# A change to a kernel

A Trainium2 kernel in raw Bass. Each change is traced through the code before it is run; then its result is given, and at the end why.

## The inputs

The reference program's inputs, by name, type and shape:

~~~text
dense_ctx: float32 [512, 16]
ids: int32 [512, 26]
tbl_0: float32 [12500, 32]
tbl_1: float32 [12500, 32]
tbl_2: float32 [1000, 32]
tbl_3: float32 [125000, 32]
tbl_4: float32 [12500, 32]
tbl_5: float32 [125000, 32]
tbl_6: float32 [1000, 32]
tbl_7: float32 [1000, 32]
tbl_8: float32 [12500, 32]
tbl_9: float32 [1000, 32]
tbl_10: float32 [1250, 32]
tbl_11: float32 [12500, 32]
tbl_12: float32 [125000, 32]
tbl_13: float32 [125000, 32]
tbl_14: float32 [1250, 32]
tbl_15: float32 [125000, 32]
tbl_16: float32 [1000, 32]
tbl_17: float32 [12500, 32]
tbl_18: float32 [1250, 32]
tbl_19: float32 [125000, 32]
tbl_20: float32 [12500, 32]
tbl_21: float32 [1250, 32]
tbl_22: float32 [125000, 32]
tbl_23: float32 [1250, 32]
tbl_24: float32 [1250, 32]
tbl_25: float32 [1250, 32]
W_top1: float32 [272, 512]
b_top1: float32 [512]
W_top2: float32 [512, 256]
b_top2: float32 [256]
W_top3: float32 [256, 1]
L0_rec_W1: float32 [128, 26, 26]
L0_rec_b1: float32 [128]
L0_rec_W2: float32 [128, 128, 26]
L0_rec_b2: float32 [128]
~~~

## The kernel

This version passes the check below. Parts that the changes do not touch are left out, as marked.

~~~python
from contextlib import ExitStack
import numpy as np
import concourse.bass as bass
from concourse import mybir
F32 = mybir.dt.float32
I32 = mybir.dt.int32
ALU = mybir.AluOpType
ACT = mybir.ActivationFunctionType
P = 128
EMB = 32
FIELDS = 26
HALF = FIELDS // 2
SHIFTS = HALF // 2 + 1
WRAP = SHIFTS - 1
HPAIR = HALF * SHIFTS
PAIRS = 2 * HPAIR + 1
C1 = PAIRS - P
C, D = (0, 5), (5, 6)
JLOW = 11
def inside(group, first):
    f0, size = group
    rows = []
    for d in range(size):
        rows.append((first, f0, d, size - d))
        first += size - d
    return rows
PC = inside(C, HPAIR)
PD = inside(D, PC[-1][0] + 1)
PONE = PD[-1][0] + 1
PCD = PONE + 1
# ... lines 31 to 33 left out
ONE = FIELDS
JW = FIELDS + 1
J1 = JW - JLOW
H = 128
BATCH = 512
TILES = BATCH // P
QUADS = 4
GROUPS = P // QUADS
GSTEP = 8
STEPS = GROUPS // GSTEP
GBANK = 4
NBANK = GBANK * QUADS
NSTEP = GSTEP * QUADS
GPROD = 4
PRODS = GROUPS // GPROD
COL_A = P + 64
COL_B = COL_A + HALF
PCOLS = COL_B + HALF + WRAP
M1 = 64 + HALF
CROSS = HALF * HALF
GRAM = J1 // 2
GSLOTS = 4
BANDS = [(64, 0, 4, 0), (96, 4, 4, 0), (0, 8, 3, 1), (32, 11, 2, 1)]
K1 = 96 + HALF
ORDER = [2, 6, 7, 9, 0, 1, 3, 4, 5, 8, 10, 11, 12, 16, 23, 24, 25, 13, 14, 15, 17, 18, 19, 20, 21, 22]
PARTS = [(0, 13, COL_A, 4), (13, 23, COL_B, 17), (23, 26, COL_B + 10, 23)]
LATE_PART = 2
BURST = 3
SMALL = [0, 1, 2, 3, 13, 14, 15, 16]
CHUNKS = [8, 8, 8, 8, 8, 10, 10, 10]
MAXC = max(CHUNKS)
SPLACE = [EMB * sum(CHUNKS[:e]) for e in range(len(SMALL) + 1)]
PICKS = [(0, 2), (2, 4), (4, 5), (5, 6), (6, 7), (7, 8)]
CROWS = P
CBITS = 7
NEEDS = [2, 6, 6]
WARM = 16
FILL = 16
D_CTX = 16
N_TOP1 = 512
N_TOP2 = 256
MT1 = N_TOP1 // P
MT2 = N_TOP2 // P
RING = [0, 1, 2, 3, 4, 5]
SETUP = [("fold", j, 2) for j in range(0, FIELDS, 2)]
SETUP += [("ctA", x, min(3, HALF - x)) for x in range(0, HALF, 3)]
SETUP += [("ctB", x, min(3, HALF - x)) for x in range(0, HALF, 3)]
SETUP += [("v0", j, min(4, FIELDS - j)) for j in range(HALF, FIELDS, 4)]
SETUP += [("v1", x, min(4, J1 - 1 - x)) for x in range(0, J1 - 1, 4)]
SETUP += [("v0", j, min(4, HALF - j)) for j in range(0, HALF, 4)]
DONE = {kind: q + 1 for q, (kind, first, n) in enumerate(SETUP)}
FOLDS = DONE["fold"]
HIGH = DONE["ctB"] + 4
HOME = [RING[q % len(RING)] for q in range(DONE["ctB"])] + [0, 1, 2, 0] + [3, 4, 5, 7] + [0, 1, 2, 0]
FREE = [max([p + 1 for p in range(q) if HOME[p] == HOME[q]], default=0) for q in range(len(SETUP))]
BEHIND = {6: 0, 8: 1, FOLDS - 1: 2, FOLDS: 3, FOLDS + 1: 4, FOLDS + 2: 5}
def dlrm_tower(nc, io, tables, out):
    with ExitStack() as ctx:
        def sb(name, shape, dt=F32):
            return ctx.enter_context(nc.sbuf_tensor(name, shape, dt))
        def sem(name):
            return ctx.enter_context(nc.semaphore(name))
        w1p = sb("w1p", [P, 2, PAIRS + 2 * CROSS])
        w1t = sb("w1t", [P, 2, 1 + GSLOTS, H])
        w2t = sb("w2t", [P, FIELDS, H])
        wt1 = sb("wt1", [P, 2, N_TOP1])
        wt1c = sb("wt1c", [D_CTX, N_TOP1])
        wt2 = sb("wt2", [P, MT1, N_TOP2])
        vec = sb("vec", [P, 9])
        dctx = sb("dctx", [D_CTX, BATCH])
        ident = sb("ident", [P, P])
        quad = sb("quad", [P, QUADS])
        b2x32 = sb("b2x32", [P, 1])
        w1s = sb("w1s", [P, PAIRS + 2 * CROSS])
        z1w = sb("z1w", [P, 1 + GSLOTS, H])
# ... lines 109 to 111 left out
        v1 = sb("v1", [P, GRAM, H])
        idx = sb("idx", [P, TILES, FIELDS], I32)
        idb = sb("idb", [P, TILES, len(SMALL) * P], I32)
# ... lines 115 to 127 left out
        t0 = sb("t0", [P, JW, P])
        t1 = sb("t1", [P, GRAM + GSLOTS, P])
        z = [sb(f"z{i}", [P, P]) for i in range(2)]
        h1 = sb("h1", [P, MT1, P])
        ones = h1[:, 0, :]
        h2 = sb("h2", [P, MT2, P])
        y = sb("y", [1, BATCH])
        bank = [ctx.enter_context(nc.psum_tensor(f"bank{i}", [P, 512], F32)) for i in range(8)]
        Z1, Z2 = bank[2], bank[1]
        L1 = [bank[3], bank[4], bank[5], bank[0]]
        L2, L3 = bank[1:3], bank[3]
        factor = bank[6][:, 0:GROUPS * HALF].rearrange("p (g f) -> p g f", f=HALF)
        def home(q):
            return bank[HOME[q]]
        def arrive(t, pick):
            return bank[6 + pick % 2] if t == 0 else bank[7]
        s_idx = [sem(f"s_idx{i}") for i in range(2)]
        s_got = [[sem(f"s_got{t}_{part}") for part in range(3)] for t in range(TILES)]
        s_w1p, s_w1t, s_vec, s_wt, s_small = (sem(n) for n in ("s_w1p", "s_w1t", "s_vec", "s_wt", "s_small"))
        s_idb = [sem(f"s_idb{i}") for i in range(2)]
        s_w2 = [sem(f"s_w2{i}") for i in range(2)]
        s_iota = sem("s_iota")
        s_oh = sem("s_oh")
        s_ch = sem("s_ch")
        s_em = sem("s_em")
        s_pick = sem("s_pick")
        s_sum = sem("s_sum")
        s_diag = sem("s_diag")
        s_late = sem("s_late")
        s_ident = sem("s_ident")
        s_w1s = sem("s_w1s")
        s_z1w = sem("s_z1w")
        s_pad = sem("s_pad")
        s_dv = sem("s_dv")
        s_cross = sem("s_cross")
        s_su = sem("s_su")
        s_sf = sem("s_sf")
# ... lines 165 to 168 left out
        s_pb = sem("s_pb")
        s_m0 = sem("s_m0")
        s_m1 = sem("s_m1")
        s_e0 = sem("s_e0")
        s_e1 = sem("s_e1")
        s_eg = sem("s_eg")
# ... lines 175 to 180 left out
        s_l2 = sem("s_l2")
        s_h2 = sem("s_h2")
        s_l3 = sem("s_l3")
        s_y = sem("s_y")
        s_out = sem("s_out")
        block = ctx.enter_context(nc.Block())
        @block.sync
        def _(sp):
            sp.dma_start(idx[:, 0, :], io["ids"][:, 0, :]).then_inc(s_idx[0], 16)
            sp.dma_start(w1p[:], io["w1p"]).then_inc(s_w1p, 16)
            sp.dma_start(w2t[:, 0:HALF, :], io["w2t"][:, 0:HALF, :]).then_inc(s_w2[0], 16)
            sp.dma_start(small[:], io["small"]).then_inc(s_small, 16)
            sp.dma_start(wt1[:], io["W_top1"][0:2 * H, :].rearrange("(c p) n -> p c n", p=P)).then_inc(s_wt, 16)
            sp.dma_start(wt1c[:], io["W_top1"][2 * H:2 * H + D_CTX, :]).then_inc(s_wt, 16)
            sp.dma_start(wt2[:], io["W_top2"].rearrange("(c p) n -> p c n", p=P)).then_inc(s_wt, 16)
            sp.wait_ge(s_y, TILES)
            sp.dma_start(out.rearrange("(o b) c -> o (b c)", o=1), y[:]).then_inc(s_out, 16)
            sp.wait_ge(s_out, 16)
        @block.gpsimd
        def _(pool):
            nc.gpsimd.memset(ones, 1.0).then_inc(s_ident, 1)
            pool.wait_ge(s_ident, 1)
            nc.gpsimd.affine_select(out=ident[:], in_=ones, compare_op=ALU.is_equal, fill=0.0, base=0,
                                    pattern=[[-1, P]], channel_multiplier=1).then_inc(s_ident, 1)
            nc.gpsimd.iota(place_of[:], pattern=[[0, 1]], base=0, channel_multiplier=1).then_inc(s_iota, 1)
            nc.gpsimd.iota(chunk_no[:], pattern=[[1, MAXC]], base=0, channel_multiplier=0).then_inc(s_iota, 1)
            for t in range(TILES):
                if t < 2:
                    pool.wait_ge(s_idx[t], 16)
                for part, (_, f1, _, g0) in enumerate(PARTS):
                    for f in range(g0, f1):
                        if f > g0 and (f - g0) % BURST == 0:
                            pool.wait_ge(s_got[t][part], 16 * (f - g0))
                        pool.indirect_dma_start(
                            rows[t][:, f, :], None, tables[f],
                            bass.IndirectOffsetOnAxis(ap=idx[:, t, f:f + 1], axis=0)).then_inc(s_got[t][part], 16)
                    pool.wait_ge(s_got[t][part], 16 * (f1 - g0))
        @block.tensor
        def _(pe):
            pe.wait_ge(s_ident, 2)
            for _ in range(WARM):
                nc.tensor.matmul(bank[7][:, 0:P], ident[:], ident[:], start=True, stop=True)
            def look_up(t, pick):
                e0, e1 = PICKS[pick]
                ps = arrive(t, pick)
                if pick == 0:
                    pe.wait_ge(s_oh, t + 1)
                if t == 0:
                    if pick == 0:
                        pe.wait_ge(s_small, 16)
                    if pick >= 2:
                        pe.wait_ge(s_pick, pick - 1)
                else:
                    pe.wait_ge(s_pick, t * len(PICKS) + pick)
                for e in range(e0, e1):
                    c = slice(SPLACE[e] - SPLACE[e0], SPLACE[e + 1] - SPLACE[e0])
                    mm = nc.tensor.matmul(ps[:, c], onehot[:, t % 2, e * P:(e + 1) * P],
                                          small[:, SPLACE[e]:SPLACE[e + 1]], start=True, stop=True)
                mm.then_inc(s_em, 1)
            def make(q):
                kind, x0, n = SETUP[q]
                ps = home(q)
                if FREE[q]:
                    pe.wait_ge(s_sf, FREE[q])
                if kind == "fold":
                    if x0 == 0:
                        pe.wait_ge(s_w1s, 1)
                        pe.wait_ge(s_w2[0], 16)
                    if x0 + n > HALF:
                        pe.wait_ge(s_w2[1], 16)
                    for i in range(n):
                        mm = nc.tensor.matmul(ps[:, i * PAIRS:(i + 1) * PAIRS], w2t[:, x0 + i, :], w1s[:, 0:PAIRS],
                                              start=True, stop=True)
                elif kind in ("ctA", "ctB"):
                    lo, c0 = (0, PAIRS) if kind == "ctA" else (HALF, PAIRS + CROSS)
                    for i in range(n):
                        mm = nc.tensor.matmul(ps[:, i * CROSS:(i + 1) * CROSS], w2t[:, lo + x0 + i, :],
                                              w1s[:, c0:c0 + CROSS], start=True, stop=True)
                elif kind == "v0":
                    if x0 in (0, HALF):
                        pe.wait_ge(s_cross, 2 if x0 else 3)
                    for i in range(n):
                        mm = nc.tensor.transpose(ps[:, i * H:(i + 1) * H], folded[:, x0 + i, 0:P], ident[:])
                elif kind == "v1":
                    if HOME[q] == 7:
                        pe.wait_ge(s_pick, len(PICKS))
                    for i in range(n):
                        mm = nc.tensor.transpose(ps[0:C1, i * H:(i + 1) * H], folded[:, JLOW + x0 + i, P:PAIRS], ident[:])
                mm.then_inc(s_su, 1)
            def step(t, s):
                b0 = 3 * (s % 2)
                if s == 0:
                    pe.wait_ge(s_pa, t + 1)
                    pe.wait_ge(s_diag, (t + 1) * LATE_PART)
                    pe.wait_ge(s_late, t + 1)
                if s == 1:
                    if t:
                        pe.wait_ge(s_y, t)
                    else:
                        pe.wait_ge(s_sf, DONE["v1"])
                if s >= 2:
                    pe.wait_ge(s_e0, t * STEPS + s - 1)
                for g in range(GSTEP):
                    G = s * GSTEP + g
                    if G % GPROD == 0:
                        pe.wait_ge(s_pb, t * PRODS + G // GPROD + 1)
                    m0 = bank[b0 + g // GBANK][:].rearrange("p (g r j) -> p g r j", g=GBANK, r=QUADS)
                    mm = nc.tensor.matmul(m0[:, g % GBANK, :, 0:JW], prod[:, G, 0:P], diag[:, G, :, :], start=True, stop=True)
                mm.then_inc(s_m0, 1)
                if s >= 2:
                    pe.wait_ge(s_e1, t * STEPS + s - 1)
                    pe.wait_ge(s_eg, t * STEPS + s - 1)
                for g in range(GSTEP):
                    G = s * GSTEP + g
                    m1 = bank[b0 + 2][0:M1, :].rearrange("p (g r j) -> p g r j", g=GSTEP, r=QUADS)
                    mm = nc.tensor.matmul(m1[:, g], prod[:, G, P:P + M1], diag[:, G, :, JLOW:], start=True, stop=True)
                mm.then_inc(s_m1, 1)
            def z2_low(j0, j1):
                for j in range(j0, j1):
                    nc.tensor.matmul(Z2[:, 0:P], v0[:, j, :], t0[:, j, :], start=j == 0, stop=False)
            def z2_high(t):
                for j in range(HALF, FIELDS):
                    nc.tensor.matmul(Z2[:, 0:P], v0[:, j, :], t0[:, j, :], start=False, stop=False)
                pe.wait_ge(s_e1, (t + 1) * STEPS)
                for x in range(GRAM):
                    k = slice(0, C1 if x == GRAM - 1 else 64 + C1)
                    mm = nc.tensor.matmul(Z2[:, 0:P], v1[k, x, :], t1[k, x, :], start=False, stop=x == GRAM - 1)
                mm.then_inc(s_z2, 1)
            def z1():
                nc.tensor.matmul(Z1[:, 0:P], z1w[:, 0, :], t0[:, ONE, :], start=True, stop=False)
                for x in range(GSLOTS):
                    mm = nc.tensor.matmul(Z1[:, 0:P], z1w[0:K1, 1 + x, :], t1[0:K1, GRAM + x, :], start=False,
                                          stop=x == GSLOTS - 1)
                mm.then_inc(s_z1, 1)
            def chunk(m):
                return slice(m * P, (m + 1) * P)
            def layer1(t):
                for m in range(MT1):
                    if m == MT1 - 1:
                        pe.wait_ge(s_z2s, t + 1)
                    nc.tensor.matmul(L1[m][:, 0:P], wt1c[:, chunk(m)], dctx[:, t * P:(t + 1) * P], start=True, stop=False)
                for m in range(MT1):
                    nc.tensor.matmul(L1[m][:, 0:P], wt1[:, 1, chunk(m)], z[1][:], start=False, stop=False)
                pe.wait_ge(s_z1s, t + 1)
                for m in range(MT1):
                    mm = nc.tensor.matmul(L1[m][:, 0:P], wt1[:, 0, chunk(m)], z[0][:], start=False, stop=True)
                    mm.then_inc(s_l1, 1)
            def layer2(t):
                for c in range(MT1):
                    pe.wait_ge(s_h1, t * MT1 + c + 1)
                    for m in range(MT2):
                        mm = nc.tensor.matmul(L2[m][:, 0:P], wt2[:, c, chunk(m)], h1[:, c, :], start=c == 0,
                                              stop=c == MT1 - 1)
                        if c == MT1 - 1:
                            mm.then_inc(s_l2, 1)
            def layer3(t):
                for c in range(MT2):
                    pe.wait_ge(s_h2, t * MT2 + c + 1)
                    mm = nc.tensor.matmul(L3[0:1, 0:P], vec[:, 7 + c:8 + c], h2[:, c, :], start=c == 0, stop=c == MT2 - 1)
                mm.then_inc(s_l3, 1)
            for q in range(DONE["ctB"]):
                make(q)
                if q in BEHIND:
                    look_up(0, BEHIND[q])
            pe.wait_ge(s_sf, FREE[DONE["ctB"]])
            for _ in range(FILL):
                nc.tensor.matmul(bank[0][:, 0:P], ident[:], ident[:], start=True, stop=True)
            for q in range(DONE["ctB"], DONE["v1"]):
                make(q)
            pe.wait_ge(s_sf, HIGH)
            pe.wait_ge(s_pad, 1)
            for t in range(TILES):
                more = t < TILES - 1
                for s in range(STEPS):
                    step(t, s)
                    if more:
                        if s == 0 and t == 0:
                            pe.wait_ge(s_sf, DONE["v1"])
                        look_up(t + 1, s)
                if t == 0:
                    pe.wait_ge(s_e0, STEPS - 1)
                    pe.wait_ge(s_e1, STEPS - 1)
                    pe.wait_ge(s_eg, STEPS - 1)
                    for q in range(DONE["v1"], len(SETUP)):
                        make(q)
                    pe.wait_ge(s_sf, len(SETUP))
                    pe.wait_ge(s_vec, 32)
                    pe.wait_ge(s_wt, 48)
                pe.wait_ge(s_e0, (t + 1) * STEPS)
                z2_low(0, 6)
                if more:
                    look_up(t + 1, 4)
                z2_low(6, HALF)
                if more:
                    look_up(t + 1, 5)
                z2_high(t)
                if t == 0:
                    pe.wait_ge(s_z1w, 1)
                pe.wait_ge(s_eg, (t + 1) * STEPS)
                z1()
                layer1(t)
                layer2(t)
                layer3(t)
        @block.scalar
        def _(act):
            act.dma_start(idb[:, 0, :], on_all(io["idt"], 0, 1)).then_inc(s_idb[0], 16)
            act.dma_start(w2t[:, HALF:FIELDS, :], io["w2t"][:, HALF:FIELDS, :]).then_inc(s_w2[1], 16)
            act.dma_start(idx[:, 1:TILES, :], io["ids"][:, 1:TILES, :]).then_inc(s_idx[1], 16)
            act.dma_start(vec[:], io["vec"]).then_inc(s_vec, 16)
            act.dma_start(w1t[:], io["w1t"]).then_inc(s_w1t, 16)
            act.dma_start(dctx[:], io["dctx"]).then_inc(s_vec, 16)
            act.dma_start(idb[:, 1:TILES, :].rearrange("p t n -> p (t n)"),
                          on_all(io["idt"], 1, TILES - 1)).then_inc(s_idb[1], 16)
            def take(q):
                kind, x0, n = SETUP[q]
                ps = home(q)
                act.wait_ge(s_su, q + 1)
                if kind == "fold":
                    ins = nc.scalar.copy(folded[:, x0:x0 + n, :],
                                         ps[:, 0:n * PAIRS].rearrange("p (j q) -> p j q", q=PAIRS))
                elif kind in ("ctA", "ctB"):
                    ins = nc.scalar.copy(ct[kind == "ctB"][:, x0:x0 + n, :, :].rearrange("p x b a -> p (x b a)"),
                                         ps[:, 0:n * CROSS])
                elif kind == "v0":
                    ins = nc.scalar.copy(v0[:, x0:x0 + n, :], ps[:, 0:n * H].rearrange("p (j h) -> p j h", h=H))
                elif kind == "v1":
                    if x0 == 0:
                        act.wait_ge(s_pad, 1)
                    src = ps[0:C1, 0:n * H].rearrange("p (j h) -> p j h", h=H)
                    slot = x0 // 2
                    ins = nc.scalar.copy(v1[0:C1, slot:slot + (n + 1) // 2, :], src[:, 0:n:2, :])
                    if n > 1:
                        ins = nc.scalar.copy(v1[64:64 + C1, slot:slot + n // 2, :], src[:, 1:n:2, :])
                ins.then_inc(s_sf, 1)
            def evict(t):
                for s in range(STEPS):
                    b0 = 3 * (s % 2)
                    act.wait_ge(s_m0, t * STEPS + s + 1)
                    if s == 0 and t:
                        act.wait_ge(s_z1, t)
                    n0 = s * NSTEP
                    for b in range(GSTEP // GBANK):
                        src = bank[b0 + b][:].rearrange("p (n j) -> p j n", n=NBANK)[:, 0:JW]
                        n = n0 + b * NBANK
                        ins = nc.scalar.copy(t0[:, :, n:n + NBANK], src)
                    ins.then_inc(s_e0, 1)
                    act.wait_ge(s_m1, t * STEPS + s + 1)
                    def low(p0, p, slots, js):
                        src = bank[b0 + 2][0:p, :].rearrange("p (n j) -> p j n", n=NSTEP)[:, js]
                        dst = t1[p0:p0 + p, slots, n0:n0 + NSTEP]
                        return nc.scalar.copy(dst, src)
                    low(0, C1, slice(0, GRAM), slice(0, J1, 2))
                    low(64, C1, slice(0, GRAM - 1), slice(1, J1 - 1, 2))
                    low(0, C1, slice(GRAM, GRAM + 1), slice(J1 - 1, J1)).then_inc(s_e1, 1)
            def spread(t, part, rs=range(QUADS)):
                f0, f1, col, _ = PARTS[part]
                if rs[0] == 0:
                    act.wait_ge(s_turn[part], t + 1)
                for r in rs:
                    ins = nc.scalar.activation(diag[:, :, r, f0:f1], prod[:, :, col:col + f1 - f0], ACT.Identity,
                                               scale=quad[:, r:r + 1])
                if rs[-1] == QUADS - 1:
                    ins.then_inc(s_diag, 1)
            def relu1(t):
                for m in range(MT1):
                    act.wait_ge(s_l1, t * MT1 + m + 1)
                    nc.scalar.activation(h1[:, m, :], L1[m][:, 0:P], ACT.Relu, bias=vec[:, 1 + m:2 + m]).then_inc(s_h1, 1)
            def relu2(t):
                for m in range(MT2):
                    act.wait_ge(s_l2, t * MT2 + m + 1)
                    nc.scalar.activation(h2[:, m, :], L2[m][:, 0:P], ACT.Relu, bias=vec[:, 5 + m:6 + m]).then_inc(s_h2, 1)
            def copy_y(t):
                act.wait_ge(s_l3, t + 1)
                nc.scalar.copy(y[0:1, t * P:(t + 1) * P].rearrange("p (r g) -> p r g", r=QUADS),
                               L3[0:1, 0:P].rearrange("p (g r) -> p r g", r=QUADS)).then_inc(s_y, 1)
            for q in range(DONE["ctB"]):
                take(q)
            spread(0, 0)
            for q in range(DONE["ctB"], HIGH):
                take(q)
            spread(0, 1)
            for q in range(HIGH, DONE["v1"]):
                take(q)
            for t in range(TILES):
                evict(t)
                if t == 0:
                    for q in range(DONE["v1"], len(SETUP)):
                        take(q)
                    act.wait_ge(s_vec, 32)
                if t < TILES - 1:
                    spread(t + 1, 0)
                act.wait_ge(s_z2, t + 1)
                nc.scalar.activation(z[1][:], Z2[:, 0:P], ACT.Identity, bias=b2x32[:, 0:1]).then_inc(s_z2s, 1)
                act.wait_ge(s_z1, t + 1)
                nc.scalar.copy(z[0][:], Z1[:, 0:P]).then_inc(s_z1s, 1)
                relu1(t)
                if t < TILES - 1:
                    spread(t + 1, 1, range(0, 3))
                relu2(t)
                if t < TILES - 1:
                    spread(t + 1, 1, range(3, QUADS))
                copy_y(t)
        @block.vector
        def _(dve):
            chain = [0]
            def link(ins):
                chain[0] += 1
                ins.then_inc(s_dv, 1)
            def linked():
                dve.wait_ge(s_dv, chain[0])
            link(nc.vector.memset(prod[:, :, PAIRS:COL_A], 0.0))
            link(nc.vector.memset(prod[:, :, PONE], 1.0))
            link(nc.vector.memset(quad[:], 0.0))
            link(nc.vector.memset(diag[:, :, :, PARTS[LATE_PART][0]:JW], 0.0))
            link(nc.vector.memset(v1[32:64, :, :], 0.0))
            linked()
            for r in range(QUADS):
                nc.vector.memset(quad[32 * r:32 * r + 32, r:r + 1], 1.0)
                link(nc.vector.memset(diag[32 * r:32 * r + 32, :, r, ONE], 1.0))
            def one_hot(t):
                if t < 2:
                    dve.wait_ge(s_idb[t], 16)
                link(nc.vector.tensor_scalar(idb[:, t, :], idb[:, t, :], CROWS - 1, None, ALU.bitwise_and))
                linked()
                nc.vector.tensor_scalar(onehot[:, t % 2, :], idb[:, t, :], placef_of[:, 0:1], None,
                                        ALU.is_equal).then_inc(s_oh, 1)
            dve.wait_ge(s_iota, 2)
            link(nc.vector.tensor_copy(placef_of[:], place_of[:]))
            link(nc.vector.tensor_copy(chunkf[:], chunk_no[:]))
            linked()
            dve.wait_ge(s_w1p, 16)
            nc.vector.tensor_tensor(w1s[:], w1p[:, 0, :], w1p[:, 1, :], ALU.add).then_inc(s_w1s, 1)
            one_hot(0)
            dve.wait_ge(s_idx[0], 16)
            dve.wait_ge(s_idx[1], 16)
            link(nc.vector.tensor_scalar(part_of[:], idx[:], CBITS, None, ALU.logical_shift_right))
            linked()
            link(nc.vector.tensor_copy(partf[:], part_of[:]))
            linked()
            for e0, f0 in ((0, 0), (4, HALF)):
                ins = nc.vector.tensor_tensor(chosen[:, :, e0:e0 + 4, :],
                                              with_dims(partf[:, 0, f0:f0 + 1], (FIELDS, TILES), (1, 4), (0, MAXC)),
                                              with_dims(chunkf[:], (0, TILES), (0, 4), (1, MAXC)), ALU.is_equal)
            ins.then_inc(s_ch, 1)
            link(nc.vector.memset(t1[:, GRAM:GRAM + GSLOTS, :], 0.0))
            link(nc.vector.memset(t1[32:64, 0:GRAM, :], 0.0))
            dve.wait_ge(s_vec, 32)
            nc.vector.tensor_scalar(b2x32[:], vec[:, 0:1], float(EMB), None, ALU.mult).then_inc(s_pad, 1)
            dve.wait_ge(s_w1t, 16)
            nc.vector.tensor_tensor(z1w[:], w1t[:, 0, :, :], w1t[:, 1, :, :], ALU.add).then_inc(s_z1w, 1)
            def pick(t, i):
                e0, e1 = PICKS[i]
                n, cs = e1 - e0, CHUNKS[e0]
                width = n * EMB * cs
                if t == 0 and i == 0:
                    dve.wait_ge(s_ch, 1)
                dve.wait_ge(s_em, t * len(PICKS) + i + 1)
                if t or i:
                    dve.wait_ge(s_sum, t * len(PICKS) + i)
                nc.vector.tensor_tensor(
                    picked[:, 0:width].rearrange("p (f k c) -> p f k c", f=n, c=cs),
                    arrive(t, i)[:, 0:width].rearrange("p (f k c) -> p f k c", f=n, c=cs),
                    with_dims(chosen[:, t, e0, 0:1], (MAXC, n), (0, EMB), (1, cs)), ALU.mult).then_inc(s_pick, 1)
                dve.wait_ge(s_pick, t * len(PICKS) + i + 1)
                nc.vector.tensor_reduce(rows[t][:, SMALL[e0]:SMALL[e0] + n, :],
                                        picked[:, 0:width].rearrange("p (f k c) -> p f k c", f=n, c=cs),
                                        mybir.AxisListType.X, ALU.add).then_inc(s_sum, 1)
            def fields_in(t, part):
                f0, f1, col, g0 = PARTS[part]
                n = f1 - f0
                dve.wait_ge(s_got[t][part], 16 * (f1 - g0))
                dve.wait_ge(s_sum, t * len(PICKS) + NEEDS[part])
                nc.vector.transpose(prod[:, :, col:col + n].rearrange("p g f -> p f g"),
                                    rows[t][:, f0:f1, :]).then_inc(s_turn[part], 1)
                dve.wait_ge(s_turn[part], t + 1)
                if part == 1:
                    dve.wait_ge(s_pa, t + 1)
                first = f0 % HALF
                nc.vector.tensor_copy(factor[:, :, first:first + n], prod[:, :, col:col + n]).then_inc(s_fac, 1)
                if part == LATE_PART:
                    for r in range(QUADS):
                        q = slice(32 * r, 32 * r + 32)
                        ins = nc.vector.tensor_copy(diag[q, :, r, f0:f1], prod[q, :, col:col + n])
                    ins.then_inc(s_late, 1)
            def half_a(t):
                if t:
                    dve.wait_ge(s_m1, t * STEPS)
                fields_in(t, 0)
                dve.wait_ge(s_fac, t * len(PARTS) + 1)
                products_a(nc.vector, prod, factor).then_inc(s_pa, 1)
            def half_b(t):
                fields_in(t, 1)
                nc.vector.tensor_copy(prod[:, :, COL_B + HALF:COL_B + HALF + WRAP],
                                      prod[:, :, COL_B:COL_B + WRAP]).then_inc(s_dup, 1)
                fields_in(t, 2)
                dve.wait_ge(s_dup, t + 1)
                dve.wait_ge(s_fac, (t + 1) * len(PARTS))
                for s in range(PRODS):
                    products_b(nc.vector, prod, factor, s * GPROD, GPROD).then_inc(s_pb, 1)
            def bands(t, s):
                if t and s == 0:
                    dve.wait_ge(s_z1, t)
                m1 = bank[3 * (s % 2) + 2]
                dve.wait_ge(s_m1, t * STEPS + s + 1)
                n = slice(s * NSTEP, (s + 1) * NSTEP)
                for p0, b, nb, slot in BANDS:
                    ins = nc.vector.tensor_copy(
                        t1[p0:p0 + HALF, GRAM + slot:GRAM + slot + nb, n],
                        m1[64:64 + HALF, :].rearrange(
                            "p (n j) -> p j n", n=NSTEP)[:, HALF - JLOW + b:HALF - JLOW + b + nb])
                ins.then_inc(s_eg, 1)
            def add(terms, second, last):
                if second:
                    linked()
                for dest, *term in terms:
                    if term[second] is not None:
                        ins = nc.vector.tensor_tensor(dest, dest, term[second], ALU.add)
                if last:
                    ins.then_inc(s_cross, 1)
                else:
                    link(ins)
            linked()
            for i in range(len(PICKS)):
                pick(0, i)
            half_a(0)
            dve.wait_ge(s_sf, DONE["fold"])
            low = low_terms(folded)
            add(low, 0, False)
            add(low, 1, True)
            dve.wait_ge(s_sf, DONE["ctA"])
            cross = cross_a(folded, ct[0])
            add(cross, 0, False)
            add(cross, 1, True)
            half_b(0)
            dve.wait_ge(s_sf, DONE["ctB"])
            cross = cross_b(folded, ct[1])
            for t in range(TILES):
                more = t < TILES - 1
                if more:
                    one_hot(t + 1)
                for s in range(STEPS):
                    bands(t, s)
                    if more:
                        pick(t + 1, s)
                    if t == 0 and s < 2:
                        add(cross, s, s == 1)
                if more:
                    for i in range(STEPS, len(PICKS)):
                        pick(t + 1, i)
                    half_a(t + 1)
                    half_b(t + 1)
def on_all(ids, t, n):
    return bass.AP(tensor=ids.tensor, offset=ids.offset + t * len(SMALL) * P, ap=[[0, P], [1, n * len(SMALL) * P]])
def with_dims(ap, *dims):
    return bass.AP(tensor=ap.tensor, offset=ap.offset, ap=[list(ap.ap[0])] + [list(d) for d in dims])
def weight(folded, j, pair, *dims):
    return with_dims(folded[:, j, pair:pair + 1], *[(dj * PAIRS + dp, n) for dj, dp, n in dims])
def low_terms(folded):
    terms = []
    nd = D[1]
    for col, o, d, n in PC:
        terms.append((weight(folded, D[0], col, (1, 0, nd), (0, 1, n)),
                      weight(folded, o + d, PCD + o * nd, (0, 1, nd), (1, nd, n)),
                      weight(folded, o, PCD + (o + d) * nd, (0, 1, nd), (1, nd, n)) if d else None))
    for col, o, d, n in PD:
        terms.append((weight(folded, 0, col, (1, 0, C[1]), (0, 1, n)),
                      weight(folded, o + d, PCD, (0, nd, C[1]), (1, 1, n)),
                      weight(folded, o, PCD + d, (0, nd, C[1]), (1, 1, n)) if d else None))
    e_src = (0, P12 - P11, 2)
    e_dst = (1, 0, 2)
    for col, o, d, n in PC + PD:
        terms.append((weight(folded, JLOW, col, e_dst, (0, 1, n)),
                      weight(folded, o + d, P11 + o, e_src, (1, 1, n)),
                      weight(folded, o, P11 + o + d, e_src, (1, 1, n)) if d else None))
    terms.append((weight(folded, JLOW, PCD, e_dst, (0, nd, C[1]), (0, 1, nd)),
                  weight(folded, D[0], P11, e_src, (0, 1, C[1]), (1, 0, nd)),
                  weight(folded, 0, P11 + D[0], e_src, (1, 0, C[1]), (0, 1, nd))))
    terms.append((weight(folded, JLOW, P11, e_dst, (0, 1, JLOW)),
                  weight(folded, 0, P11 + JLOW, e_src, (1, 0, JLOW)), None))
    terms.append((weight(folded, JLOW + 1, P12, (0, 1, JLOW)),
                  weight(folded, 0, P12 + JLOW + 1, (1, 0, JLOW)), None))
    return terms
def crossed(ct, x, a, *dims):
    return with_dims(ct[:, x, 0, a:a + 1], (HALF, HALF), *[(dx * HALF * HALF + da, n) for dx, da, n in dims])
def cross_a(folded, ct):
    def dest(col, *dims):
        return weight(folded, HALF, col, (1, 0, HALF), *dims)
    terms = []
    for col, o, d, n in PC + PD:
        terms.append((dest(col, (0, 1, n)), crossed(ct, o + d, o, (1, 1, n)),
                      crossed(ct, o, o + d, (1, 1, n)) if d else None))
    terms.append((dest(PCD, (0, D[1], C[1]), (0, 1, D[1])),
                  crossed(ct, D[0], 0, (0, 1, C[1]), (1, 0, D[1])),
                  crossed(ct, 0, D[0], (1, 0, C[1]), (0, 1, D[1]))))
    for x, col in ((JLOW, P11), (JLOW + 1, P12)):
        terms.append((dest(col, (0, 1, x + 1)), crossed(ct, x, 0, (0, 1, x + 1)), None))
        terms.append((dest(col, (0, 1, x)), None, crossed(ct, 0, x, (1, 0, x))))
    return terms
def cross_b(folded, ct):
    terms = []
    for d in range(SHIFTS):
        for i, n, up in ((0, HALF - d, d), (HALF - d, d, d - HALF)):
            if n:
                terms.append((weight(folded, 0, d * HALF + i, (1, 0, HALF), (0, 1, n)),
                              crossed(ct, i + up, i, (1, 1, n)), crossed(ct, i, i + up, (1, 1, n)) if d else None))
    return terms
def products_a(eng, prod, factor):
    def field(f, n=1):
        return prod[:, :, COL_A + f:COL_A + f + n]
    for col, o, d, n in PC + PD:
        eng.tensor_tensor(prod[:, :, col:col + n], factor[:, :, o:o + n], field(o + d, n), ALU.mult)
    eng.tensor_tensor(prod[:, :, PCD:P11].rearrange("p g (c d) -> p g c d", d=D[1]),
                      with_dims(factor[:, :, C[0]:], (HALF, GROUPS), (1, C[1]), (0, D[1])),
                      with_dims(field(D[0]), (PCOLS, GROUPS), (0, C[1]), (1, D[1])), ALU.mult)
    for x, col in ((JLOW, P11), (JLOW + 1, P12)):
        ins = eng.tensor_tensor(prod[:, :, col:col + x + 1], factor[:, :, 0:x + 1],
                                with_dims(field(x), (PCOLS, GROUPS), (0, x + 1)), ALU.mult)
    return ins
def products_b(eng, prod, factor, g0, groups):
    dst = prod[:, g0:g0 + groups, 0:HPAIR].rearrange("p g (d i) -> p g d i", i=HALF)
    left = with_dims(factor[:, g0:g0 + groups, :], (HALF, groups), (0, SHIFTS), (1, HALF))
    right = with_dims(prod[:, g0:g0 + groups, COL_B:COL_B + HALF], (PCOLS, groups), (1, SHIFTS), (1, HALF))
    return eng.tensor_tensor(dst, left, right, ALU.mult)
# ... lines 704 to 721 left out
    ids = f["ids"][:, ORDER]
# ... lines 723 to 729 left out
    w1p = np.zeros((P, 2, PAIRS + 2 * CROSS), np.float32)
# ... lines 731 to 743 left out
    w1t = np.zeros((P, 2, 1 + GSLOTS, H), np.float32)
# ... lines 745 to 750 left out
    vec = np.concatenate([f["L0_rec_b2"].reshape(1, P), f["b_top1"].reshape(MT1, P), f["b_top2"].reshape(MT2, P),
                          f["W_top3"].reshape(MT2, P)]).T
# ... lines 753 to 764 left out
def kernel(**inputs):
# ... lines 766 to 771 left out
    for name, a in laid.items():
        a = np.ascontiguousarray(a)
        arrays[f"in_{name}_dram"] = a
        aps[name] = nc.dram_tensor(f"in_{name}_dram", a.shape, mybir.dt.from_np(a.dtype), kind="ExternalInput").ap()
    out = nc.dram_tensor("out_0_dram", (BATCH, 1), F32, kind="ExternalOutput").ap()
# ... lines 777 to 780 left out
~~~

## The check

Each version is built for the chip and then run in the instruction-level simulator with its race detector on. The run must end, and the outputs must be finite and agree with the reference within bounds. A version can fail by a data race, a semaphore race, a deadlock, NaN or inf, wrong values, a read of memory that it has not written, or a refusal by the build. The simulator fills memory that was never written with NaN and refuses most reads of bytes that still belong to an earlier tile. The race detector takes semaphore waits and drains, with what follows from them, as order. Queue order serves between TensorE's matmuls and transposes, except in the row-tile case below; on another engine it does not order a compute instruction's write after an earlier compute instruction's read, whatever the distance. It also counts as data races, when nothing orders them, two engines on one PSUM bank and 32-partition quadrant, reads included; two matmuls from different row tiles of one tiling mode into one bank and quadrant; and two Pool instructions in which different Q7 cores both read or both write the same 16 partitions, the cores being counted from each operand's start partition. A wait on an engine's compute instruction covers its earlier compute instructions. Most reads of SBUF or PSUM bytes last written under another tensor's name are refused, padding included.

## Change 1, to the kernel above

~~~diff
--- before.py
+++ after.py
@@ -58,7 +58,7 @@
 ORDER = [2, 6, 7, 9, 0, 1, 3, 4, 5, 8, 10, 11, 12, 16, 23, 24, 25, 13, 14, 15, 17, 18, 19, 20, 21, 22]
 PARTS = [(0, 13, COL_A, 4), (13, 23, COL_B, 17), (23, 26, COL_B + 10, 23)]
 LATE_PART = 2
-BURST = 3
+PAUSES = [(0, 8), (0, 12), (1, 20), (2, 25)]
 SMALL = [0, 1, 2, 3, 13, 14, 15, 16]
 CHUNKS = [8, 8, 8, 8, 8, 10, 10, 10]
 MAXC = max(CHUNKS)
@@ -75,6 +75,7 @@
 MT1 = N_TOP1 // P
 MT2 = N_TOP2 // P
 RING = [0, 1, 2, 3, 4, 5]
+W2PARTS = [(0, 6), (6, 14), (14, 26)]
 SETUP = [("fold", j, 2) for j in range(0, FIELDS, 2)]
 SETUP += [("ctA", x, min(3, HALF - x)) for x in range(0, HALF, 3)]
 SETUP += [("ctB", x, min(3, HALF - x)) for x in range(0, HALF, 3)]
@@ -84,9 +85,9 @@
 DONE = {kind: q + 1 for q, (kind, first, n) in enumerate(SETUP)}
 FOLDS = DONE["fold"]
 HIGH = DONE["ctB"] + 4
-HOME = [RING[q % len(RING)] for q in range(DONE["ctB"])] + [0, 1, 2, 0] + [3, 4, 5, 7] + [0, 1, 2, 0]
+HOME = [RING[q % len(RING)] for q in range(DONE["ctB"])] + [0, 1, 2, 0] + [3, 4, 5, 7] + [6, 7, 6, 7]
 FREE = [max([p + 1 for p in range(q) if HOME[p] == HOME[q]], default=0) for q in range(len(SETUP))]
-BEHIND = {6: 0, 8: 1, FOLDS - 1: 2, FOLDS: 3, FOLDS + 1: 4, FOLDS + 2: 5}
+BEHIND = {10: 0, 12: 1, FOLDS: 2, FOLDS + 1: 3, FOLDS + 2: 4, FOLDS + 3: 5}
 def dlrm_tower(nc, io, tables, out):
     with ExitStack() as ctx:
         def sb(name, shape, dt=F32):
@@ -140,12 +141,12 @@
         def home(q):
             return bank[HOME[q]]
         def arrive(t, pick):
-            return bank[6 + pick % 2] if t == 0 else bank[7]
-        s_idx = [sem(f"s_idx{i}") for i in range(2)]
+            return bank[6 + pick % 2] if t < 2 else bank[7]
+        s_idx = sem("s_idx")
         s_got = [[sem(f"s_got{t}_{part}") for part in range(3)] for t in range(TILES)]
         s_w1p, s_w1t, s_vec, s_wt, s_small = (sem(n) for n in ("s_w1p", "s_w1t", "s_vec", "s_wt", "s_small"))
         s_idb = [sem(f"s_idb{i}") for i in range(2)]
-        s_w2 = [sem(f"s_w2{i}") for i in range(2)]
+        s_w2 = [sem(f"s_w2{i}") for i in range(len(W2PARTS))]
         s_iota = sem("s_iota")
         s_oh = sem("s_oh")
         s_ch = sem("s_ch")
@@ -186,9 +187,9 @@
         block = ctx.enter_context(nc.Block())
         @block.sync
         def _(sp):
-            sp.dma_start(idx[:, 0, :], io["ids"][:, 0, :]).then_inc(s_idx[0], 16)
+            sp.dma_start(idx[:], io["ids"]).then_inc(s_idx, 16)
             sp.dma_start(w1p[:], io["w1p"]).then_inc(s_w1p, 16)
-            sp.dma_start(w2t[:, 0:HALF, :], io["w2t"][:, 0:HALF, :]).then_inc(s_w2[0], 16)
+            sp.dma_start(idb[:, 0, :], on_all(io["idt"], 0, 1)).then_inc(s_idb[0], 16)
             sp.dma_start(small[:], io["small"]).then_inc(s_small, 16)
             sp.dma_start(wt1[:], io["W_top1"][0:2 * H, :].rearrange("(c p) n -> p c n", p=P)).then_inc(s_wt, 16)
             sp.dma_start(wt1c[:], io["W_top1"][2 * H:2 * H + D_CTX, :]).then_inc(s_wt, 16)
@@ -204,17 +205,17 @@
                                     pattern=[[-1, P]], channel_multiplier=1).then_inc(s_ident, 1)
             nc.gpsimd.iota(place_of[:], pattern=[[0, 1]], base=0, channel_multiplier=1).then_inc(s_iota, 1)
             nc.gpsimd.iota(chunk_no[:], pattern=[[1, MAXC]], base=0, channel_multiplier=0).then_inc(s_iota, 1)
+            pool.wait_ge(s_idx, 16)
             for t in range(TILES):
-                if t < 2:
-                    pool.wait_ge(s_idx[t], 16)
                 for part, (_, f1, _, g0) in enumerate(PARTS):
                     for f in range(g0, f1):
-                        if f > g0 and (f - g0) % BURST == 0:
-                            pool.wait_ge(s_got[t][part], 16 * (f - g0))
                         pool.indirect_dma_start(
                             rows[t][:, f, :], None, tables[f],
                             bass.IndirectOffsetOnAxis(ap=idx[:, t, f:f + 1], axis=0)).then_inc(s_got[t][part], 16)
-                    pool.wait_ge(s_got[t][part], 16 * (f1 - g0))
+                        if (part, f) in PAUSES:
+                            if part == 2:
+                                pool.wait_ge(s_got[t][1], 16 * (PARTS[1][1] - PARTS[1][3]))
+                            pool.wait_ge(s_got[t][part], 16 * (f + 1 - g0))
         @block.tensor
         def _(pe):
             pe.wait_ge(s_ident, 2)
@@ -225,11 +226,13 @@
                 ps = arrive(t, pick)
                 if pick == 0:
                     pe.wait_ge(s_oh, t + 1)
-                if t == 0:
-                    if pick == 0:
-                        pe.wait_ge(s_small, 16)
-                    if pick >= 2:
-                        pe.wait_ge(s_pick, pick - 1)
+                if t == 0 and pick == 0:
+                    pe.wait_ge(s_small, 16)
+                if t == 1 and pick < 2:
+                    pe.wait_ge(s_sf, len(SETUP))
+                if t < 2:
+                    if t or pick >= 2:
+                        pe.wait_ge(s_pick, t * len(PICKS) + pick - 1)
                 else:
                     pe.wait_ge(s_pick, t * len(PICKS) + pick)
                 for e in range(e0, e1):
@@ -245,9 +248,9 @@
                 if kind == "fold":
                     if x0 == 0:
                         pe.wait_ge(s_w1s, 1)
-                        pe.wait_ge(s_w2[0], 16)
-                    if x0 + n > HALF:
-                        pe.wait_ge(s_w2[1], 16)
+                    for i, (j0, j1) in enumerate(W2PARTS):
+                        if x0 == j0:
+                            pe.wait_ge(s_w2[i], 16)
                     for i in range(n):
                         mm = nc.tensor.matmul(ps[:, i * PAIRS:(i + 1) * PAIRS], w2t[:, x0 + i, :], w1s[:, 0:PAIRS],
                                               start=True, stop=True)
@@ -259,10 +262,12 @@
                 elif kind == "v0":
                     if x0 in (0, HALF):
                         pe.wait_ge(s_cross, 2 if x0 else 3)
+                    if x0 == 0:
+                        pe.wait_ge(s_pb, PRODS)
                     for i in range(n):
                         mm = nc.tensor.transpose(ps[:, i * H:(i + 1) * H], folded[:, x0 + i, 0:P], ident[:])
                 elif kind == "v1":
-                    if HOME[q] == 7:
+                    if HOME[q] >= 6:
                         pe.wait_ge(s_pick, len(PICKS))
                     for i in range(n):
                         mm = nc.tensor.transpose(ps[0:C1, i * H:(i + 1) * H], folded[:, JLOW + x0 + i, P:PAIRS], ident[:])
@@ -284,6 +289,8 @@
                     G = s * GSTEP + g
                     if G % GPROD == 0:
                         pe.wait_ge(s_pb, t * PRODS + G // GPROD + 1)
+                    if t and s == 0 and g == GBANK:
+                        pe.wait_ge(s_h2, t * MT2)
                     m0 = bank[b0 + g // GBANK][:].rearrange("p (g r j) -> p g r j", g=GBANK, r=QUADS)
                     mm = nc.tensor.matmul(m0[:, g % GBANK, :, 0:JW], prod[:, G, 0:P], diag[:, G, :, :], start=True, stop=True)
                 mm.then_inc(s_m0, 1)
@@ -353,39 +360,44 @@
                 more = t < TILES - 1
                 for s in range(STEPS):
                     step(t, s)
-                    if more:
-                        if s == 0 and t == 0:
-                            pe.wait_ge(s_sf, DONE["v1"])
+                    if t and s == 0:
+                        layer3(t - 1)
+                    if t and more:
                         look_up(t + 1, s)
+                    if t == 0 and s in (1, 2):
+                        for q in range(DONE["v1"] + 2 * s - 2, DONE["v1"] + 2 * s):
+                            make(q)
+                pe.wait_ge(s_e0, (t + 1) * STEPS)
                 if t == 0:
-                    pe.wait_ge(s_e0, STEPS - 1)
-                    pe.wait_ge(s_e1, STEPS - 1)
-                    pe.wait_ge(s_eg, STEPS - 1)
-                    for q in range(DONE["v1"], len(SETUP)):
-                        make(q)
-                    pe.wait_ge(s_sf, len(SETUP))
+                    look_up(1, 0)
+                    look_up(1, 1)
                     pe.wait_ge(s_vec, 32)
                     pe.wait_ge(s_wt, 48)
-                pe.wait_ge(s_e0, (t + 1) * STEPS)
                 z2_low(0, 6)
-                if more:
+                if t == 0:
+                    look_up(1, 2)
+                elif more:
                     look_up(t + 1, 4)
                 z2_low(6, HALF)
-                if more:
+                if t == 0:
+                    look_up(1, 3)
+                elif more:
                     look_up(t + 1, 5)
                 z2_high(t)
                 if t == 0:
+                    look_up(1, 4)
                     pe.wait_ge(s_z1w, 1)
                 pe.wait_ge(s_eg, (t + 1) * STEPS)
                 z1()
+                if t == 0:
+                    look_up(1, 5)
                 layer1(t)
                 layer2(t)
-                layer3(t)
+            layer3(TILES - 1)
         @block.scalar
         def _(act):
-            act.dma_start(idb[:, 0, :], on_all(io["idt"], 0, 1)).then_inc(s_idb[0], 16)
-            act.dma_start(w2t[:, HALF:FIELDS, :], io["w2t"][:, HALF:FIELDS, :]).then_inc(s_w2[1], 16)
-            act.dma_start(idx[:, 1:TILES, :], io["ids"][:, 1:TILES, :]).then_inc(s_idx[1], 16)
+            for i, (j0, j1) in enumerate(W2PARTS):
+                act.dma_start(w2t[:, j0:j1, :], io["w2t"][:, j0:j1, :]).then_inc(s_w2[i], 16)
             act.dma_start(vec[:], io["vec"]).then_inc(s_vec, 16)
             act.dma_start(w1t[:], io["w1t"]).then_inc(s_w1t, 16)
             act.dma_start(dctx[:], io["dctx"]).then_inc(s_vec, 16)
@@ -424,6 +436,8 @@
                         n = n0 + b * NBANK
                         ins = nc.scalar.copy(t0[:, :, n:n + NBANK], src)
                     ins.then_inc(s_e0, 1)
+                    if s == 0 and t:
+                        copy_y(t - 1)
                     act.wait_ge(s_m1, t * STEPS + s + 1)
                     def low(p0, p, slots, js):
                         src = bank[b0 + 2][0:p, :].rearrange("p (n j) -> p j n", n=NSTEP)[:, js]
@@ -432,6 +446,9 @@
                     low(0, C1, slice(0, GRAM), slice(0, J1, 2))
                     low(64, C1, slice(0, GRAM - 1), slice(1, J1 - 1, 2))
                     low(0, C1, slice(GRAM, GRAM + 1), slice(J1 - 1, J1)).then_inc(s_e1, 1)
+                    if t == 0 and s in (1, 2):
+                        for q in range(DONE["v1"] + 2 * s - 2, DONE["v1"] + 2 * s):
+                            take(q)
             def spread(t, part, rs=range(QUADS)):
                 f0, f1, col, _ = PARTS[part]
                 if rs[0] == 0:
@@ -464,8 +481,6 @@
             for t in range(TILES):
                 evict(t)
                 if t == 0:
-                    for q in range(DONE["v1"], len(SETUP)):
-                        take(q)
                     act.wait_ge(s_vec, 32)
                 if t < TILES - 1:
                     spread(t + 1, 0)
@@ -475,11 +490,11 @@
                 nc.scalar.copy(z[0][:], Z1[:, 0:P]).then_inc(s_z1s, 1)
                 relu1(t)
                 if t < TILES - 1:
-                    spread(t + 1, 1, range(0, 3))
+                    spread(t + 1, 1, range(0, 2))
                 relu2(t)
                 if t < TILES - 1:
-                    spread(t + 1, 1, range(3, QUADS))
-                copy_y(t)
+                    spread(t + 1, 1, range(2, QUADS))
+            copy_y(TILES - 1)
         @block.vector
         def _(dve):
             chain = [0]
@@ -504,30 +519,25 @@
                 linked()
                 nc.vector.tensor_scalar(onehot[:, t % 2, :], idb[:, t, :], placef_of[:, 0:1], None,
                                         ALU.is_equal).then_inc(s_oh, 1)
+            link(nc.vector.memset(t1[:, GRAM:GRAM + GSLOTS, :], 0.0))
+            link(nc.vector.memset(t1[32:64, 0:GRAM, :], 0.0))
             dve.wait_ge(s_iota, 2)
             link(nc.vector.tensor_copy(placef_of[:], place_of[:]))
             link(nc.vector.tensor_copy(chunkf[:], chunk_no[:]))
             linked()
-            dve.wait_ge(s_w1p, 16)
-            nc.vector.tensor_tensor(w1s[:], w1p[:, 0, :], w1p[:, 1, :], ALU.add).then_inc(s_w1s, 1)
-            one_hot(0)
-            dve.wait_ge(s_idx[0], 16)
-            dve.wait_ge(s_idx[1], 16)
+            dve.wait_ge(s_idx, 16)
             link(nc.vector.tensor_scalar(part_of[:], idx[:], CBITS, None, ALU.logical_shift_right))
             linked()
             link(nc.vector.tensor_copy(partf[:], part_of[:]))
+            dve.wait_ge(s_w1p, 16)
+            nc.vector.tensor_tensor(w1s[:], w1p[:, 0, :], w1p[:, 1, :], ALU.add).then_inc(s_w1s, 1)
             linked()
             for e0, f0 in ((0, 0), (4, HALF)):
                 ins = nc.vector.tensor_tensor(chosen[:, :, e0:e0 + 4, :],
                                               with_dims(partf[:, 0, f0:f0 + 1], (FIELDS, TILES), (1, 4), (0, MAXC)),
                                               with_dims(chunkf[:], (0, TILES), (0, 4), (1, MAXC)), ALU.is_equal)
             ins.then_inc(s_ch, 1)
-            link(nc.vector.memset(t1[:, GRAM:GRAM + GSLOTS, :], 0.0))
-            link(nc.vector.memset(t1[32:64, 0:GRAM, :], 0.0))
-            dve.wait_ge(s_vec, 32)
-            nc.vector.tensor_scalar(b2x32[:], vec[:, 0:1], float(EMB), None, ALU.mult).then_inc(s_pad, 1)
-            dve.wait_ge(s_w1t, 16)
-            nc.vector.tensor_tensor(z1w[:], w1t[:, 0, :, :], w1t[:, 1, :, :], ALU.add).then_inc(s_z1w, 1)
+            one_hot(0)
             def pick(t, i):
                 e0, e1 = PICKS[i]
                 n, cs = e1 - e0, CHUNKS[e0]
@@ -602,7 +612,6 @@
             linked()
             for i in range(len(PICKS)):
                 pick(0, i)
-            half_a(0)
             dve.wait_ge(s_sf, DONE["fold"])
             low = low_terms(folded)
             add(low, 0, False)
@@ -611,10 +620,22 @@
             cross = cross_a(folded, ct[0])
             add(cross, 0, False)
             add(cross, 1, True)
+            half_a(0)
             half_b(0)
             dve.wait_ge(s_sf, DONE["ctB"])
             cross = cross_b(folded, ct[1])
-            for t in range(TILES):
+            add(cross, 0, False)
+            bands(0, 0)
+            add(cross, 1, True)
+            bands(0, 1)
+            one_hot(1)
+            bands(0, 2)
+            bands(0, 3)
+            for i in range(len(PICKS)):
+                pick(1, i)
+            half_a(1)
+            half_b(1)
+            for t in range(1, TILES):
                 more = t < TILES - 1
                 if more:
                     one_hot(t + 1)
@@ -622,8 +643,6 @@
                     bands(t, s)
                     if more:
                         pick(t + 1, s)
-                    if t == 0 and s < 2:
-                        add(cross, s, s == 1)
                 if more:
                     for i in range(STEPS, len(PICKS)):
                         pick(t + 1, i)
~~~

### Trace

1. Hunks in order, no judgement.
- Constants: `BURST` is replaced by `PAUSES`; `W2PARTS` is new; `HOME` for the last four setup items becomes `[6, 7, 6, 7]`; `BEHIND` moves later.
- `arrive`: tile 1 now uses banks 6 and 7. `s_idx` becomes one semaphore; `s_w2` has three entries.
- Sync: one `idx` load, `idb[:, 0]` here. Pool: one `s_idx` wait, pauses by `PAUSES`.
- PE `look_up`, `make`, `step`: new waits on `s_sf`, `s_w2`, `s_pb`, `s_h2`.
- PE tile loop: `layer3` moves one tile later; low v0 transposes after steps 1 and 2 of tile 0; tile 1 lookups after tile 0's steps.
- ACT: three `w2t` loads; `copy_y` and `take` inside `evict`; `spread` split 2/2.
- DVE prologue: t1 memsets earlier, `one_hot(0)` later, six lines removed. DVE main: `half_a(0)` later, tile 0 unrolled, the loop starts at t = 1.

2. Setup counts. fold gives 13 items, ctA 5, ctB 5, high v0 4, v1 4, low v0 4. So `DONE` is fold 13, ctA 18, ctB 23, v1 31, and `len(SETUP)` is 35; `HIGH` is 27. `HOME`: q23–26 use banks 0,1,2,0, q27–30 use 3,4,5,7, q31–34 use 6,7,6,7. `FREE`: q23 is 19, q27 is 22, q28 is 23, q29 is 18, q30 and q31 are 0, q32 is 31, q33 is 32, q34 is 33. `BEHIND` is {10:0, 12:1, 13:2, 14:3, 15:4, 16:5}. All six keys are below 23, so all six tile 0 lookups are issued.

3. Loads. `W2PARTS` starts at 0, 6 and 14, and fold x0 runs 0, 2, ..., 24, so each start is hit and each wait precedes the first fold that reads its part: x0 = 4 reads fields 4 and 5, x0 = 12 reads 12 and 13. ctA and ctB come after all folds. Closed by `if x0 == j0`.

4. Pool gathers. Part 0 issues f = 4..12: at f = 8 the wait is 16*5 = 80 with exactly five issued, at f = 12 it is 144 with nine. Part 1 issues 17..22: at 20 the wait is 64 with four. Part 2 issues 23..25, then waits for 96 on part 1 and 48 on part 2. Could a partial count be met by other DMAs? Every such wait equals all that were issued on that semaphore, so none of them is ambiguous. DVE waits for 144, 96 and 48, the full totals.

5. DVE prologue order. `chosen` reads `partf` and `chunkf`, both linked and followed by `linked()`. `idx` is covered by `dve.wait_ge(s_idx, 16)`. `w1s` waits for `s_w1p`. `one_hot(0)` waits for `s_idb[0]`, and PE's lookup waits for `s_oh`. Nothing there needs PE, so PE's wait after make(10) ends.

6. Tile 0 lookups alternate between banks 6 and 7. Pick 2 waits for `s_pick` 1, which is the read of bank 6 by pick 0; pick 5 waits for 4. `half_a(0)` writes `factor` in bank 6 only after DVE has run all six picks, each behind its `s_em`. No bank overlap between PE and DVE there.

7. Does moving `half_a(0)` behind `cross_a` make a cycle? ACT does take(0..22) before `spread(0, 0)`, so `s_sf` reaches 23 without DVE's transposes. DVE waits for 13, then 18, and adds `s_cross` 1 and 2. Then `half_a(0)` raises `s_turn[0]` and frees ACT. PE make(23) waits for `s_cross` 2, which has come. No cycle.

8. Low v0 in banks 6 and 7. make(31) has x0 = 0 and waits for `s_pb` 8, after the last `factor` read of tile 0, and for `s_cross` 3. make(32) waits for `s_sf` 31, the eviction of q30 from bank 7. The `s_cross` 3 increment follows `bands(0, 0)`, which needs only step(0, 0). That order is sound.

9. The six removed prologue lines. Two, the t1 memsets, reappear above. The other four are:
`dve.wait_ge(s_vec, 32)`
`nc.vector.tensor_scalar(b2x32[:], ... ALU.mult).then_inc(s_pad, 1)`
`dve.wait_ge(s_w1t, 16)`
`nc.vector.tensor_tensor(z1w[:], ... ALU.add).then_inc(s_z1w, 1)`
Are they placed again elsewhere? The hunk's own count agrees with no re-entry: 30 lines minus 11 plus 6 is 25. The next hunks add `half_a(0)`, `add`, `bands`, `one_hot(1)`, `pick`, `half_a(1)`, `half_b(1)` and the new loop head; the header `-611,10 +620,22` is 13 added and 1 removed. No added line in the Pool, ACT or sync hunks names `s_pad`, `s_z1w`, `b2x32` or `z1w` either. The left-out declaration lines are untouched by the diff. So `s_pad` and `s_z1w` have no increment.

10. Who still waits? In `take`, kind v1: `if x0 == 0: act.wait_ge(s_pad, 1)`; q27 has x0 = 0. In the PE stream, before the tile loop: `pe.wait_ge(s_sf, HIGH)` then `pe.wait_ge(s_pad, 1)`. Neither line is in the diff. Later there is also `pe.wait_ge(s_z1w, 1)`.

11. Following it. ACT takes q23–26 (`s_sf` 27), does `spread(0, 1)` after `half_b(0)`'s first transpose, then take(27) waits for `s_su` 28 and for `s_pad` 1 with the value 0. PE issues make(27..30): needs 22, 23, 18 on `s_sf` and `s_pick` 6, all met. It passes `s_sf` 27 and stops at `s_pad`. DVE finishes `half_b(0)`, does `add(cross, 0, False)`, and `bands(0, 0)` waits for `s_m1` 1 from step(0, 0), which PE never reaches. Sync waits for `s_y` 4. Pool runs out its gathers. Nothing left can raise `s_pad`.

12. Remaining places, briefly. `layer3(t - 1)` into bank 3 comes between steps 0 and 1 of tile t; step 1 writes bank 3 behind `s_y` t, and `copy_y(t - 1)` raises it in `evict` before the wait on `s_m1`, so that shift closes. Step 0's new `s_h2` wait precedes the second group's writes to bank 1, where L2's first half lived. `b2x32` and `z1w` would be read unwritten, but only after the stop.

13. Weighing. The prologue accesses before the stop are ordered by steps 3 to 8. The unwritten `b2x32` and `z1w` lie behind waits that never pass. The missing `s_pad` increment is certain on every schedule and is met before tile 0's first step, so the forecast is a run that does not end: PE and ACT wait on `s_pad` for ever.

Verdict before the run: it deadlocks (chance of passing: 2 in 100).

### Result

The version deadlocked.

~~~text
DeadlockException: Deadlock detected!
simulate(): machine quiescent with 29 timeline(s) still parked — deadlock:
  core 0 I-1230: parked on SemWait { wait: SyncWait { sync_type: semaphore, id: 134, ant_name: Some("s_pad"), wait_mode: sem_ge_imm, wait_value: Some(1), wait_reg: None }, receive_overhead_ns: 8 }
  core 0 I-1668: parked on SemWait { wait: SyncWait { sync_type: semaphore, id: 147, ant_name: Some("s_m1"), wait_mode: sem_ge_imm, wait_value: Some(1), wait_reg: None }, receive_overhead_ns: 7 }
[cut]
~~~

## Trying a fix

Steps 9 to 11 found this fault: I-1230 is parked on `s_pad` at 0 against 1, and I-1668 on `s_m1` 1. The message is cut. A repair restores the four dropped lines on DVE before `bands(0, 0)`; ahead of `half_a(0)` the prologue stays short.

~~~diff
--- before.py
+++ after.py
@@ -621,4 +621,8 @@
             add(cross, 0, False)
             add(cross, 1, True)
+            dve.wait_ge(s_vec, 32)
+            nc.vector.tensor_scalar(b2x32[:], vec[:, 0:1], float(EMB), None, ALU.mult).then_inc(s_pad, 1)
+            dve.wait_ge(s_w1t, 16)
+            nc.vector.tensor_tensor(z1w[:], w1t[:, 0, :, :], w1t[:, 1, :, :], ALU.add).then_inc(s_z1w, 1)
             half_a(0)
             half_b(0)
~~~

DVE raises `s_pad` and `s_z1w` before any wait that needs step(0, 0), and the two loads they read depend on no engine, so no cycle forms. `s_pad` still follows the memsets of `v1` and `t1`. The risk is a second fault in the newly reached tile code: low v0 in banks 6 and 7, delayed `layer3`, and tile 1 lookups. Their waits, recounted, close, so a pass is likely. Chance of passing: 88 in 100.

The patched version passed the check.

The pass confirms that the restored writes and increments suffice in the simulator; no chip ran the patched version. The patch cures the fault and gives up no part of the change. The same lines could also stand between `half_b(0)` and `bands(0, 0)`. The forecast's "depend on no engine" is false: ACT issues the awaited loads, though before its first wait. The message gives only the wait value 1; the 0 comes from the code. No hunk was tested alone.

## Why change 1 failed

The deciding rule, that a wait ends only if something raises its semaphore, comes from the code and the message. In the kernel before the change, the VectorE prologue raised `s_pad` and `s_z1w` ahead of every pick and of `bands(0, 0)`.

A chip would hang too (not run): the Trainium skill's page on debugging hangs lists unsatisfiable semaphore waits as a cause.

The trace in hindsight. The forecast was right, by the real cause. Steps 9, 10 and 11 decided it and hold: the removed increments, the surviving waits, and VectorE's stop, which agrees with the message.

The second fault of steps 9, 12 and 13, `b2x32` and `z1w` unwritten, is absent from the patched version, which writes both again. That version also passed with the moves of steps 3 to 8 and 12, so the simulator found no fault in them. Its pass says nothing of the chip.

To carry over. When a change moves or removes lines, list each removed `then_inc` and find where it reappears, then search for the waits on that semaphore left on any engine.
